# A change to a kernel

A Trainium2 kernel in raw Bass. Each change is traced through the code before it is run; then its result is given, and at the end why.

## The inputs

From the reference program:

~~~python
kernel_name = 'mk_recurrent_d1_jaxref_r4_8e75fa'
~~~

The reference program's inputs, by name, type and shape:

~~~text
L0_attn_x: float32 [8, 1024, 256]
L0_attn_Wq: float32 [256, 256]
L0_attn_Wk: float32 [256, 256]
L0_attn_Wv: float32 [256, 256]
L0_attn_Wo: float32 [256, 256]
L0_attn_rel_emb: float32 [32, 16]
L0_ffn_router_weight: float32 [8, 256]
L0_ffn_gate_up_proj: float32 [8, 512, 256]
L0_ffn_down_proj: float32 [8, 256, 256]
~~~

## The kernel

This version passes the check below. Parts that the changes do not touch are left out, as marked.

~~~python
from contextlib import ExitStack
from types import SimpleNamespace
import concourse.bass as bass
from concourse import mybir
F32 = mybir.dt.float32
BF16 = mybir.dt.bfloat16
I32 = mybir.dt.int32
U32 = mybir.dt.uint32
ALU = mybir.AluOpType
ACT = mybir.ActivationFunctionType
AX = mybir.AxisListType
P = 128
B, S, D = 8, 1024, 256
H, HD = 16, 16
G = 4
NG = H // G
T = S // P
NT = B * T
KD = D // P
E, F = 8, 256
NU = B * NG
EPS = 1e-5
BIG = 1.0e30
LOWEST = -3.0e38
NBUCKET = 32
NREL = 2 * P + P
QCAP = B * S
# ... lines 28 to 33 left out
KROWS = NTERM * HD
MROWS = 3
def ahead(nc, ctx, prefix, shapes):
    tensors = {name: ctx.enter_context(nc.sbuf_tensor(prefix + name, shape, F32))
               for name, shape in shapes.items()}
    return SimpleNamespace(loaded=ctx.enter_context(nc.semaphore(prefix + "loaded")), **tensors)
def phase_a(nc, x, cst, ffn, att, xs, xT_dram, slots_dram, dl_dram, fvec_dram, frow_dram, tab, unused):
    with ExitStack() as ctx:
        def sb(name, shape, dt=F32):
            return ctx.enter_context(nc.sbuf_tensor("a_" + name, shape, dt))
        def sem(name):
            return ctx.enter_context(nc.semaphore("a_" + name))
        ps = ctx.enter_context(nc.psum_tensor("a_ps", [P, 8, 512], F32))
        xb = sb("xb", [P, 2, T, D])
        xn = sb("xn", [P, 2, T, D])
        xT = sb("xT", [P, 2, KD, S])
        wr = sb("wr", [P, KD, E])
        ident = att.ident
        lowerf = sb("lowerf", [P, P])
        lower = sb("lower", [P, P], BF16)
        ones = sb("ones", [P, P], BF16)
        rev = sb("rev", [P, T, E])
        eoff = sb("eoff", [P, T, E])
# ... lines 57 to 78 left out
        slot = sb("slot", [P, 2, 2 * T], U32)
        dl = sb("dl", [P, 2, T])
# ... lines 81 to 88 left out
        tiles = sb("tiles", [1, E])
# ... lines 90 to 94 left out
        x_loaded = [sem(f"x_loaded{n}") for n in range(2)]
        cst_loaded = sem("cst_loaded")
        dve = sem("dve")
        passed = sem("passed")
# ... lines 99 to 131 left out
        block = ctx.enter_context(nc.Block())
        @block.sync
        def _(sp):
            for dst, name in ((wr, "wr"), (ident, "ident"), (lowerf, "lower"),
                              (rev, "rev"), (eoff, "eoff"), (fone, "fone")):
                sp.dma_start(dst[:], cst[name]).then_inc(cst_loaded, 16)
            sp.dma_start(rel[0:NBUCKET, :], cst["rel"]).then_inc(cst_loaded, 16)
            def load(blk, j):
                sp.dma_start(xb[:, j], x[bass.ds(blk * S, S), :].rearrange("(t p) d -> p t d", p=P)
                             ).then_inc(x_loaded[j], 16)
            def store(blk, j):
                sp.wait_ge(xT_ready, blk * 4 + 4)
                sp.dma_start(xT_dram[bass.ds(blk, 1)].rearrange("o p k s -> (o p) k s"),
                             xT[:, j]).then_inc(xT_stored[j], 16)
                sp.wait_ge(slot_ready, blk + 1)
                sp.dma_start(slots_dram[bass.ds(blk, 1)].rearrange("o p s -> (o p) s"),
                             slot[:, j]).then_inc(slot_stored[j], 16)
                sp.dma_start(dl_dram[bass.ds(blk, 1)].rearrange("o p s -> (o p) s"),
                             dl[:, j]).then_inc(slot_stored[j], 16)
            load(0, 0)
            load(1, 1)
            sp.wait_ge(f_ready, 1)
            sp.dma_start(fvec_dram.rearrange("(h c) r -> h c r", c=2), fsb[:]).then_inc(f_stored, 16)
            sp.wait_ge(zero_ready, 1)
            for e in range(E):
                sp.dma_start(xs[DUMMY + e * P:DUMMY + (e + 1) * P, :], zero[:]).then_inc(dummy_done, 16)
            def for_later(blk):
                sp.dma_start(ffn.wgu[:, bass.ds(blk, 1)], cst["wgu"][:, bass.ds(blk, 1)]).then_inc(ffn.loaded, 16)
                sp.dma_start(ffn.wd[:, bass.ds(blk, 1)], cst["wd"][:, bass.ds(blk, 1)]).then_inc(ffn.loaded, 16)
                share = 2 * H // B
                sp.dma_start(frow_dram[bass.ds(blk * share, share)],
                             fvec_dram[bass.ds(blk * share, share), :].unsqueeze(1).to_broadcast([share, P, NREL])
                             ).then_inc(f_stored, 16)
            sp.wait_ge(f_stored, 16)
            with sp.Fori(0, B // 2 - 1) as i:
# ... lines 167 to 209 left out
        def _(act):
            def root(blk):
                act.wait_ge(var_ready, blk + 1)
                nc.scalar.activation(sd[:], var[:], ACT.Sqrt).then_inc(sd_ready, 1)
            root(0)
            def block_(i, j, last):
                blk = i * 2 + j
                if not isinstance(i, int) or i:
                    act.wait_ge(xT_stored[j], i * 16)
                for c in range(4):
                    act.wait_ge(xnT_psum, blk * 4 + c + 1)
                    nc.scalar.copy(xT[:, j, :, c * 256:(c + 1) * 256],
                                   ps[:, c % 2, :].rearrange("p (k s) -> p k s", k=KD)
                                   ).then_inc(xT_ready, 1)
                    if c == 2 and not last:
                        root(blk + 1)
            pairs(act, block_)
# ... lines 227 to 352 left out
        def _(pe):
# ... lines 354 to 358 left out
            def block_(i, j):
# ... lines 360 to 378 left out
                ins.then_inc(lg_psum, 1)
# ... lines 380 to 392 left out
            M.matmul(ps[:, 3, 0:E], ones[:], acum[:, T, :], start=True, stop=True).then_inc(cnt_psum, 1)
def phase_b(nc, cst, ffn, att, frow_dram, xs, ys, tab):
    U = 4
    with ExitStack() as ctx:
        def sb(name, shape, dt=F32):
            return ctx.enter_context(nc.sbuf_tensor("b_" + name, shape, dt))
        def sem(name):
            return ctx.enter_context(nc.semaphore("b_" + name))
        ps = ctx.enter_context(nc.psum_tensor("b_ps", [P, 8, 512], F32))
        xt_ps, gu_ps, ht_ps, y_ps = (ps[:, 2 * n:2 * n + 2] for n in range(4))
        wgu, wd, ident = ffn.wgu, ffn.wd, att.ident
        xt = sb("xt", [P, U, D])
        xT = sb("xT", [P, 2, KD, P])
        th = sb("th", [P, 2, F])
        ga = sb("ga", [P, 2, F])
        h = sb("h", [P, 2, F])
        hT = sb("hT", [P, 2, KD, P])
        y = sb("y", [P, 2, D])
        x_loaded = [sem(f"x_loaded{n}") for n in range(U)]
# ... lines 412 to 414 left out
        th_ready = sem("th_ready")
# ... lines 416 to 432 left out
        block = ctx.enter_context(nc.Block())
        @block.sync
        def _(sp):
            def body(i, j):
                t = i * U + j
                if not fixed(t) or t >= U:
                    sp.wait_ge(xT_psum, t - U + 1)
                row = nc.sync.value_load(tab[0:1, 0, bass.ds(t, 1)], min_val=0, max_val=NROW - P)
                sp.dma_start(xt[:, j, :], xs[bass.ds(row, P), :]).then_inc(x_loaded[j], 16)
            skewed = (frow_dram.rearrange("n p r -> n (p r)")[:, P - 1:P - 1 + P * (NREL - 1)]
                      .rearrange("n (p r) -> n p r", p=P))
            assert NX // U - 2 == 2 * H
            for j in range(U):
                body(0, j)
            for dst, name in ((att.wqkv, "wqkv"), (att.cos, "cos"), (att.sin, "sin")):
                sp.dma_start(dst[:], cst[name]).then_inc(att.loaded, 16)
            with sp.Fori(1, NX // U - 1) as i:
                for j in range(U):
                    body(i, j)
                sp.dma_start(att.bias[:, bass.ds(i - 1, 1), :].rearrange("p o r -> p (o r)"),
                             skewed[bass.ds(i - 1, 1), :, 0:2 * P].rearrange("o p r -> (o p) r")
                             ).then_inc(att.loaded, 16)
            for j in range(U):
                body(NX // U - 1, j)
        @block.gpsimd
        def _(pool):
            def body(i, j):
                t = i * U + j
                pool.wait_ge(y_ready, t + 1)
                pool.dma_start(ys[bass.ds(t * P, P), :], y[:, j % 2, :]).then_inc(y_stored[j % 2], 16)
            loop(pool, body)
            for n in range(2):
                pool.wait_ge(y_stored[n], 16 * (NX // 2))
        @block.tensor
        def _(pe):
            M = nc.tensor
            pe.wait_ge(ffn.loaded, 16 * 2 * E)
            def transpose_x(i, jj):
                t, j = i * U + jj, jj % U
                pe.wait_ge(x_loaded[j], (i + jj // U) * 16 + 16)
                if not fixed(t) or t >= 2:
                    pe.wait_ge(xT_ready, t - 1)
                for k in range(KD):
                    ins = M.transpose(xt_ps[:, j % 2, k * P:(k + 1) * P], xt[:, j, k * P:(k + 1) * P], ident[:])
                ins.then_inc(xT_psum, 1)
            def gate_up(t, j, e):
# ... lines 479 to 481 left out
                for k in range(KD):
                    ins = M.matmul(gu_ps[:, j % 2, :], xT[:, j % 2, k, :],
                                   wgu[:, bass.ds(e, 1), k, :].rearrange("p o n -> p (o n)"),
                                   start=(k == 0), stop=(k == KD - 1))
                ins.then_inc(gu_psum, 1)
            def transpose_h(t, j):
# ... lines 488 to 492 left out
                ins.then_inc(hT_psum, 1)
# ... lines 494 to 504 left out
            def body(i, j):
                t = i * U + j
                if not fixed(t) or t < NX - 1:
                    transpose_x(i, j + 1)
                gate_up(t, j, expert(t))
                if not fixed(t) or t >= 1:
                    transpose_h(t - 1, (j - 1) % U)
                if not fixed(t) or t >= 2:
                    down(t - 2, (j - 2) % U, expert(t - 2))
# ... lines 514 to 526 left out
            def tanh(t, j):
                act.wait_ge(gu_psum, t + 1)
                if not fixed(t) or t >= 2:
                    act.wait_ge(ga_ready, t - 1)
                nc.scalar.activation(th[:, j % 2, :], gu_ps[:, j % 2, 0:F], ACT.Tanh,
                                     scale=0.5).then_inc(th_ready, 1)
# ... lines 533 to 538 left out
            def body(i, j):
                t = i * U + j
                if not fixed(t) or t < NX - 1:
                    copy_x(t + 1, (j + 1) % U)
                tanh(t, j)
                if not fixed(t) or t >= 1:
                    copy_h(t - 1, (j - 1) % U)
# ... lines 546 to 549 left out
        def _(v):
            V = nc.vector
            def swiglu(t, j):
                v.wait_ge(th_ready, t + 1)
                V.scalar_tensor_tensor(out=ga[:, j % 2, :], in0=th[:, j % 2, :], scalar=1.0,
                                       in1=gu_ps[:, j % 2, 0:F], op0=ALU.add, op1=ALU.mult).then_inc(ga_ready, 1)
# ... lines 556 to 558 left out
                V.tensor_tensor(h[:, j % 2, :], gu_ps[:, j % 2, F:2 * F], ga[:, j % 2, :],
                                ALU.mult).then_inc(h_ready, 1)
            def copy_y(i, jj):
# ... lines 562 to 565 left out
                V.tensor_copy(y[:, j % 2, :], y_ps[:, j % 2, 0:D]).then_inc(y_ready, 1)
            def body(i, j):
                t = i * U + j
                swiglu(t, j)
                if not fixed(t) or t >= 2:
                    copy_y(i, j - 2)
# ... lines 572 to 578 stand in the diff
        def sem(name):
            return ctx.enter_context(nc.semaphore("c_" + name))
        ps = ctx.enter_context(nc.psum_tensor("c_ps", [P, 8, 512], F32))
        NS = 3
        st_ps = [ps[:, n, :] for n in range(NS)]
        o_ps = ps[:, 3:5].rearrange("p b n -> p (b n)")
        NR = 3
        ring = [ps[:, 5 + n, :] for n in range(NR)]
        PS = 2 * G
        ident, wqkv, cos, sin = att.ident, att.wqkv, att.cos, att.sin
        tables = att.bias[:].rearrange("p (h c) r -> p h c r", c=2)
        bias, biasT = tables[:, :, 0], tables[:, :, 1]
        xT = sb("xT", [P, KD, S])
        qst = sb("qst", [P, NG, G, S], BF16)
        kst = sb("kst", [P, NG, G, S], BF16)
        vst = sb("vst", [P, NG, T, G, 2 * HD])
# ... lines 595 to 601 stand in the diff
        mx = sb("mx", [P, G * T])
        mpart = [sb(f"mpart{n}", [G * T, P], BF16) for n in range(3)]
        mr = sb("mr", [G * T, P])
        prob = sb("prob", [P, PS, S])
# ... lines 606 to 611 stand in the diff
        passed = sem("passed")
        x_loaded = sem("x_loaded")
# ... lines 614 to 635 left out
        o_ready = sem("o_ready")
        rs_ready = sem("rs_ready")
# ... lines 638 to 643 stand in the diff
            for qt in range(T):
# ... lines 645 to 676 left out
        PROJ_AT = (19, 29, 44, 50)
# ... lines 678 to 683 stand in the diff
            fixed = isinstance(u, int)
            todo = []
            if not fixed or -1 <= u < NU - 1:
                todo += [*zip(MAX_AT, MAXI), (MT_AT, ("mT",))]
            if not fixed or -2 <= u < NU - 2:
# ... lines 689 to 691 left out
            if fixed and u < 0:
                late = [("ring", it) for _, it in todo if it not in QKT + PROJ]
                early = [("ring", it) for _, it in todo if it in QKT + PROJ]
                split = [("p1", c) for c in range(2)] if u > START else []
# ... lines 696 to 731 left out
        def steps(u):
            r = 0
            for st in plan_of(u):
                if st[0] == "ring":
                    st = (*st, r)
                    r += 1
                yield st
        def later(u, n):
            return not isinstance(u, int) or u >= n
        block = ctx.enter_context(nc.Block())
        @block.sync
        def _(sp):
# ... lines 744 to 748 left out
            def load_stacks(u, j):
                for n, ready in enumerate((p0_ready, p1_ready, p2_ready)):
                    sp.wait_ge(ready, u * 2 + 2)
                    sp.dma_start(part_dram[n], part[n][:]).then_inc(part_stored, 16)
                sp.wait_ge(part_stored, u * 48 + 48)
                half = G * HD * S
                for stack, terms, at in ((qst, QTERM, 0), (kst, KTERM, half)):
                    t = 0
                    while t < NTERM:
# ... lines 758 to 761 left out
                        src = bass.AP(tensor=part_dram.tensor, offset=terms[t] * 2 * half + at,
                                      ap=[[step * 2 * half, n], [G * S, HD], [1, G * S]])
                        sp.dma_start(stack[t * HD:(t + n) * HD, j % NG].rearrange("p h s -> p (h s)"),
                                     src).then_inc(stack_loaded[j % 2], 16)
# ... lines 766 to 771 left out
            def store(u, j, b):
                sp.wait_ge(cn_ready, u + 1)
# ... lines 774 to 779 stand in the diff
                    store(u - 1, (j - 1) % NG, i if j else i - 1)
                if QKT[0] in items:
# ... lines 782 to 792 stand in the diff
        @block.tensor
        def _(pe):
            M = nc.tensor
# ... lines 796 to 812 left out
            def proj(i, j, p, bank):
                if p == 0 and j % NG == 0:
                    pe.wait_ge(x_loaded, (i + j // NG) * 16 + 16)
# ... lines 816 to 858 left out
            def back(u):
# ... lines 860 to 862 left out
                ins.then_inc(o_ready, 1)
            def body(u, i, j):
                for st in steps(u):
# ... lines 866 to 873 left out
                    elif st[0] == "ring":
# ... lines 875 to 881 left out
                        elif it[0] == "mT":
                            mT(u + 1, bank)
                        else:
                            maxi(u + 1, i, j + 1, it, bank)
            pe.wait_ge(att.loaded, 16 * NW)
            run(pe, body)
            pv(NU - 1, NG - 1, *PV[-1])
            back(NU - 1)
        @block.vector
        def _(v):
            V = nc.vector
# ... lines 893 to 898 stand in the diff
                bank = bank[:, 0:per * keys].rearrange("p (h k) -> p h k", h=per)
                out = mp[:].rearrange("p (h q) n -> p h q n", h=G)[:, h0:h0 + per, qt, :]
                if kind == "near":
# ... lines 902 to 904 left out
                    else:
                        v.sem_inc(passed, 1)
                    for h in range(per):
                        ins = V.tensor_tensor_reduce(
                            out=bank[:, h, keys - wn:keys], in0=bank[:, h, keys - wn:keys],
                            in1=biasT[:, (j % NG) * G + h0 + h, 2 * P - wn:2 * P],
                            scale=1.0, scalar=LOWEST, op0=ALU.add, op1=ALU.max,
# ... lines 912 to 914 left out
                ins.then_inc(max_done, 1)
# ... lines 916 to 945 left out
            def body(u, i, j):
                for st in steps(u):
                    if st[0] == "piece" and st[2][2] == 0:
                        add_bias(u, j, st[1], *st[2][:2])
                    elif st[0] == "norm":
                        norm(u - 1, i, j - 1)
                    elif st[0] == "ring" and st[1][0] not in ("proj", "qkT"):
                        it, r = st[1:]
                        v.wait_ge(ring_full, ring_no(u, r) + 1)
                        if it[0] == "mT":
                            mT(u + 1, ring[bank_no(u, r)])
                        else:
                            maxi(u + 1, j + 1, it, ring[bank_no(u, r)])
# ... lines 959 to 961 left out
        def _(act):
            def proj(u, j, p, bank):
# ... lines 964 to 966 left out
                nc.scalar.copy(qkf[:, at, :], src[:, :, 0:w]).then_inc(qkf_ready, 1)
                nc.scalar.copy(vst[:, j % NG, at, :, 0:HD],
                               src[:, :, w:w + G * HD].rearrange("p t (h z) -> p t h z", z=HD)).then_inc(v_ready, 1)
            def qkT(u, c, bank):
# ... lines 971 to 973 left out
                nc.scalar.copy(part[0][:, at], bank).then_inc(p0_ready, 1)
                nc.scalar.copy(rest[:, at], bank).then_inc(flat_ready, 1)
# ... lines 976 to 979 left out
            def piece(u, q, kt, h, c, e):
                if h == 0 and c == 0 and (later(u, 1) or kt >= 2):
# ... lines 982 to 984 left out
                else:
# ... lines 986 to 996 stand in the diff
                        copy_o(u - 1)
                    elif st[0] == "p1":
                        second(u + 2, st[1])
                    elif st[0] == "ring" and st[1][0] in ("proj", "qkT"):
                        it, r = st[1:]
                        act.wait_ge(ring_full, ring_no(u, r) + 1)
                        if it[0] == "proj":
# ... lines 1004 to 1009 stand in the diff
        def _(pool):
            nc.gpsimd.memset(vst[:, :, :, :, HD + 1:2 * HD], 0.0).then_inc(vones, 1)
            nc.gpsimd.memset(vst[:, :, :, :, HD:HD + 1], 1.0).then_inc(vones, 1)
            pool.wait_ge(att.loaded, 16 * NW)
            def unit(u):
                wh = G * HD // 2
                def halves(a):
                    return a.rearrange("p t (a z) -> p t a z", a=2)
                for c in range(2):
                    at = slice(4 * c, 4 * c + 4)
                    pool.wait_ge(qkf_ready, u * 4 + (2 * c + 2))
                    if later(u, 1) or c:
                        pool.wait_ge(qk_ready, u * 2 + c)
                    nc.gpsimd.tensor_tensor(ra[:], qkf[:, at, :], cos[:, at, :], ALU.mult).then_inc(rope_step, 1)
                    for o in range(2):
                        to, of = slice(o * wh, (o + 1) * wh), slice((1 - o) * wh, (2 - o) * wh)
                        nc.gpsimd.tensor_tensor(halves(rb[:])[:, :, :, to], halves(qkf[:, at, :])[:, :, :, of],
                                                halves(sin[:, at, :])[:, :, :, to], ALU.mult).then_inc(rope_step, 1)
                    pool.wait_ge(rope_step, u * 6 + (3 * c + 3))
                    nc.gpsimd.tensor_tensor(qk[:, at, :], ra[:], rb[:], ALU.add).then_inc(qk_ready, 1)
                for c in range(2):
                    at = slice(c * 512, (c + 1) * 512)
                    pool.wait_ge(flat_ready, u * 2 + (c + 1))
                    nc.gpsimd.tensor_tensor(rest[:, at], rest[:, at], part[0][:, at],
                                            ALU.subtract).then_inc(rest_ready, 1)
                for c in range(2):
                    at = slice(c * 512, (c + 1) * 512)
# ... lines 1037 to 1216 stand in the diff
    xT_dram = nc.dram_tensor("xT", [B, P, KD, S], F32, kind="Internal").ap()
    slots_dram = nc.dram_tensor("slots", [B, P, 2 * T], U32, kind="Internal").ap()
    dl_dram = nc.dram_tensor("logit_diff", [B, P, T], F32, kind="Internal").ap()
# ... lines 1220 to 1225 stand in the diff
        unused = ctx.enter_context(nc.sbuf_tensor("unused", [P, E], F32))
        with ExitStack() as to_c:
            att = ahead(nc, to_c, "att_", {
                "ident": [P, P],
                "wqkv": [P, KD, NG, 3 * G * HD],
                "cos": [P, T, 2 * G * HD],
                "sin": [P, T, 2 * G * HD],
                "bias": [P, 2 * H, 2 * P],
            })
            with ExitStack() as to_b:
# ... lines 1236 to 1243 stand in the diff
    f32 = np.float32
    inv = (f32(1.0) / np.power(f32(10000.0), np.arange(0, HD, 2, dtype=f32) / f32(HD))).astype(f32)
    ang = np.outer(np.arange(S, dtype=f32), inv).astype(f32)
    cos, sin = np.cos(ang), np.sin(ang)
    c16 = np.concatenate([cos, cos], 1)
    s16 = np.concatenate([-sin, sin], 1)
    scale = f32(1.0 / math.sqrt(HD))
# ... lines 1251 to 1307 left out
~~~

## The check

Each version is built for the chip and then run in the instruction-level simulator with its race detector on. The run must end, and the outputs must be finite and agree with the reference within bounds. A version can fail by a data race, a semaphore race, a deadlock, NaN or inf, wrong values, a read of memory that it has not written, or a refusal by the build. The simulator fills memory that was never written with NaN and refuses most reads of bytes that still belong to an earlier tile.

## Change 1, to the kernel above

~~~diff
--- before.py
+++ after.py
@@ -572,7 +572,7 @@
             loop(v, body)
             copy_y(NX // U, -2)
             copy_y(NX // U, -1)
-def phase_c(nc, att, xT_dram, part_dram, ctx_dram):
+def phase_c(nc, att, xT_dram, part_dram, ctx_dram, slots_dram, dl_dram, unused, ys, gate_dram):
     with ExitStack() as ctx:
         def sb(name, shape, dt=F32):
             return ctx.enter_context(nc.sbuf_tensor("c_" + name, shape, dt))
@@ -595,7 +595,7 @@
         qkf = sb("qkf", [P, T, 2 * G * HD])
         ra = sb("ra", [P, T // 2, 2 * G * HD])
         rb = sb("rb", [P, T // 2, 2 * G * HD])
-        qk = sb("qk", [P, T, 2 * G * HD])
+        qk = qkf
         part = [sb(f"part{n}", [P, S], BF16) for n in range(3)]
         rest = sb("rest", [P, S])
         mp = sb("mp", [P, G * T, 3])
@@ -606,6 +606,20 @@
         oT = sb("oT", [P, S])
         rs = sb("rs", [P, T * G])
         cn = sb("cn", [P, 2, T, G * HD])
+        TU = NT // NU
+        slot = sb("slot", [P, B, 2 * T], U32)
+        yf = sb("yf", [P, B, 2 * T])
+        yg = sb("yg", [P, B, 2 * T])
+        dl = sb("dl", [P, B, T])
+        ex = sb("ex", [P, B, T])
+        w1 = sb("w1", [P, B, T])
+        w2 = sb("w2", [P, B, T])
+        yrow = sb("yrow", [P, NU, 2, TU])
+        yw = sb("yw", [P, NU, 2, TU])
+        row_now = sb("row_now", [P, 2, TU], U32)
+        w_now = sb("w_now", [P, 2, TU])
+        y = sb("y", [P, 2, TU, D])
+        z = sb("z", [P, TU, D])
         kones = sem("kones")
         vones = sem("vones")
         mp_set = sem("mp_set")
@@ -638,6 +652,17 @@
         cn_ready = sem("cn_ready")
         cn_stored = [sem(f"cn_stored{n}") for n in range(2)]
         NW = 3 + 2 * H
+        tab_loaded = sem("tab_loaded")
+        w_step = sem("w_step")
+        y_step = sem("y_step")
+        yrow_ready = sem("yrow_ready")
+        now_ready = sem("now_ready")
+        y_loaded = sem("y_loaded")
+        z_step = sem("z_step")
+        z_ready = sem("z_ready")
+        th_ready = sem("th_ready")
+        g_ready = sem("g_ready")
+        g_stored = sem("g_stored")
         NSTACK = 6
         def max_items():
             out = []
@@ -678,6 +703,7 @@
         MT_AT = 55
         P1_AT = 18
         END_AT = (2, 5, 6)
+        GATE_AT = 40
         START = -3
         assert len(MAX_AT) == NMAX
         def plan(u):
@@ -774,6 +800,8 @@
                 sp.dma_start(ctx_dram[bass.ds(b * S, S), j * G * HD:(j + 1) * G * HD]
                              .rearrange("(t p) d -> p t d", p=P), cn[:, j % 2]).then_inc(cn_stored[j % 2], 16)
             load_x(0)
+            sp.dma_start(slot[:], slots_dram.rearrange("b p s -> p b s")).then_inc(tab_loaded, 16)
+            sp.dma_start(dl[:], dl_dram.rearrange("b p s -> p b s")).then_inc(tab_loaded, 16)
             def body(u, i, j):
                 items = ring_of(u)
                 if later(u, 1):
@@ -782,11 +810,18 @@
                     if later(u, -1):
                         sp.wait_ge(stack_loaded[(j + 1) % 2], (i * 2 + (j + 1) // 2 + 1) * 16 * NSTACK)
                     load_stacks(u + 2, (j + 2) % NG)
+                if later(u, 0):
+                    store_gate(u)
                 if MAXI[0] in items:
                     load_m(u + 1, (j + 1) % NG)
                 if j == 0 and not (isinstance(i, int) and i == B - 1):
                     load_x(i + 1)
+            def store_gate(u):
+                sp.wait_ge(g_ready, u + 1)
+                sp.dma_start(gate_dram[bass.ds(u * TU * P, TU * P), :].rearrange("(t p) d -> p t d", p=P),
+                             z[:]).then_inc(g_stored, 16)
             run(sp, body)
+            sp.wait_ge(g_stored, 16 * NU)
             store(NU - 1, NG - 1, B - 1)
             for n in range(2):
                 sp.wait_ge(cn_stored[n], 16 * (NU // 2))
@@ -893,6 +928,31 @@
             V.memset(mp[:], LOWEST).then_inc(mp_set, 1)
             v.wait_ge(mp_set, 1)
             V.memset(kst[KROWS:KROWS + MROWS].rearrange("p a h s -> p (a h s)"), 1.0).then_inc(kones, 1)
+            v.wait_ge(tab_loaded, 32)
+            V.tensor_copy(yf[:], slot[:]).then_inc(y_step, 1)
+            v.wait_ge(y_step, 1)
+            for e in range(1, E):
+                V.tensor_scalar(yg[:], slot[:], float(e * QCAP), None, ALU.is_ge).then_inc(y_step, 1)
+                v.wait_ge(y_step, 2 * e)
+                V.scalar_tensor_tensor(out=yf[:], in0=yg[:], scalar=unused[:, e - 1:e], in1=yf[:],
+                                       op0=ALU.mult, op1=ALU.subtract, reverse1=True).then_inc(y_step, 1)
+                v.wait_ge(y_step, 2 * e + 1)
+            for c in range(2):
+                V.tensor_copy(yrow[:, :, c, :].rearrange("p (b j) t -> p b j t", b=B),
+                              yf[:, :, c * T:(c + 1) * T].rearrange("p b (j t) -> p b j t", t=TU)
+                              ).then_inc(yrow_ready, 1)
+            v.wait_ge(w_step, 1)
+            V.tensor_scalar(w2[:], ex[:], 1.0, None, ALU.add).then_inc(w_step, 1)
+            v.wait_ge(w_step, 2)
+            V.reciprocal(w2[:], w2[:]).then_inc(w_step, 1)
+            v.wait_ge(w_step, 3)
+            V.tensor_scalar(w1[:], w2[:], 0.5, None, ALU.mult).then_inc(w_step, 1)
+            v.wait_ge(w_step, 4)
+            V.tensor_tensor(w2[:], w1[:], ex[:], ALU.mult).then_inc(w_step, 1)
+            v.wait_ge(w_step, 5)
+            for c, w in enumerate((w1, w2)):
+                V.tensor_copy(yw[:, :, c, :].rearrange("p (b j) t -> p b j t", b=B),
+                              w[:].rearrange("p b (j t) -> p b j t", t=TU)).then_inc(yrow_ready, 1)
             v.wait_ge(att.loaded, 16 * NW)
             def maxi(u, j, it, bank):
                 kind, qt, h0, per, k0, keys = it
@@ -986,11 +1046,16 @@
                     act.wait_ge(st_full, u * NP + q + 1)
                 nc.scalar.activation(prob[:, (kt * G + h) % PS, c:e], st_ps[q % NS][:, 0:e - c],
                                      ACT.Exp).then_inc(exped, 1)
+            def tanh(u):
+                act.wait_ge(z_ready, u + 1)
+                nc.scalar.activation(y[:, 0], z[:], ACT.Tanh, scale=0.5).then_inc(th_ready, 1)
             def copy_o(u):
                 act.wait_ge(pv_done, u * NPV + NPV)
                 nc.scalar.copy(oT[:], o_ps).then_inc(oT_ready, 1)
             def body(u, i, j):
-                for st in steps(u):
+                for n, st in enumerate(steps(u)):
+                    if n == GATE_AT and later(u, 0):
+                        tanh(u)
                     if st[0] == "piece":
                         piece(u, st[1], *st[2])
                     elif st[0] == "last":
@@ -1004,6 +1069,8 @@
                             proj(u + 3, j + 3, it[1], ring[bank_no(u, r)])
                         else:
                             qkT(u + 2, it[1], ring[bank_no(u, r)])
+            act.wait_ge(tab_loaded, 32)
+            nc.scalar.activation(ex[:], dl[:], ACT.Exp).then_inc(w_step, 1)
             run(act, body)
             copy_o(NU - 1)
         @block.gpsimd
@@ -1037,180 +1104,165 @@
                     pool.wait_ge(p1_ready, u * 2 + (c + 1))
                     nc.gpsimd.tensor_tensor(part[2][:, at], rest[:, at], part[1][:, at],
                                             ALU.subtract).then_inc(p2_ready, 1)
-            unit(0)
-            with pool.Fori(1, NU) as u:
+            def gather(u):
+                if later(u, 1):
+                    pool.wait_ge(g_ready, u)
+                nc.gpsimd.tensor_copy(row_now[:], yrow[:, bass.ds(u, 1)].rearrange("p o c t -> p (o c) t")
+                                      ).then_inc(now_ready, 1)
+                nc.gpsimd.tensor_copy(w_now[:], yw[:, bass.ds(u, 1)].rearrange("p o c t -> p (o c) t")
+                                      ).then_inc(now_ready, 1)
+                pool.wait_ge(now_ready, u * 2 + 2)
+                pool.sem_inc(passed, 1)
+                for c in range(2):
+                    for t in range(TU):
+                        nc.gpsimd.indirect_dma_start(
+                            y[:, c, t, :], None, ys[:, :],
+                            bass.IndirectOffsetOnAxis(ap=row_now[:, c, t:t + 1], axis=0)
+                        ).then_inc(y_loaded, 16)
+            def gate(u, half):
+                if half == 0:
+                    pool.wait_ge(y_loaded, u * (16 * 2 * TU) + 16 * 2 * TU)
+                    nc.gpsimd.tensor_tensor(y[:].rearrange("p c t d -> p (c t) d"), y[:].rearrange("p c t d -> p (c t) d"),
+                                            w_now[:].rearrange("p c t -> p (c t)").unsqueeze(2)
+                                            .to_broadcast([P, 2 * TU, D]), ALU.mult).then_inc(z_step, 1)
+                    pool.wait_ge(z_step, u * 2 + 1)
+                    if later(u, 1):
+                        pool.wait_ge(g_stored, u * 16)
+                    nc.gpsimd.tensor_tensor(z[:], y[:, 0], y[:, 1], ALU.add).then_inc(z_ready, 1)
+                else:
+                    pool.wait_ge(th_ready, u + 1)
+                    nc.gpsimd.tensor_tensor(y[:, 1], y[:, 0], z[:], ALU.mult).then_inc(z_step, 1)
+                    pool.wait_ge(z_step, u * 2 + 2)
+                    nc.gpsimd.tensor_tensor(z[:], z[:], y[:, 1], ALU.add).then_inc(g_ready, 1)
+            AHEAD = 3
+            for u in range(AHEAD):
                 unit(u)
-def phase_d(nc, x, cst, ctx_dram, ys, slots_dram, dl_dram, unused, out):
+            pool.wait_ge(yrow_ready, 4)
+            gather(0)
+            unit(AHEAD)
+            gate(0, 0)
+            gate(0, 1)
+            with pool.Fori(1, NU - AHEAD) as u:
+                gather(u)
+                unit(u + AHEAD)
+                gate(u, 0)
+                gate(u, 1)
+            for u in range(NU - AHEAD, NU):
+                gather(u)
+                gate(u, 0)
+                gate(u, 1)
+def phase_d(nc, x, cst, ident, ctx_dram, gate_dram, out):
     with ExitStack() as ctx:
         def sb(name, shape, dt=F32):
             return ctx.enter_context(nc.sbuf_tensor("d_" + name, shape, dt))
         def sem(name):
             return ctx.enter_context(nc.semaphore("d_" + name))
-        ps = ctx.enter_context(nc.psum_tensor("d_ps", [P, 8, 512], F32))
-        ident = sb("ident", [P, P])
+        ps = ctx.enter_context(nc.psum_tensor("d_ps", [P, 4, 512], F32))
         wo = sb("wo", [P, KD, D])
-        slot = sb("slot", [P, B, 2 * T], U32)
-        yf = sb("yf", [P, B, 2 * T])
-        yg = sb("yg", [P, B, 2 * T])
-        yi = sb("yi", [P, B, 2 * T], U32)
-        dl = sb("dl", [P, B, T])
-        ex = sb("ex", [P, B, T])
-        den = sb("den", [P, B, T])
-        w1 = sb("w1", [P, B, T])
-        w2 = sb("w2", [P, B, T])
         cx = sb("cx", [P, 2, T, D])
         xr = sb("xr", [P, 2, T, D])
-        y1 = sb("y1", [P, 2, T, D])
-        y2 = sb("y2", [P, 2, T, D])
+        g2 = sb("g2", [P, 2, T, D])
         cT = sb("cT", [P, 2, D])
-        fa = sb("fa", [P, 2, D])
-        fb = sb("fb", [P, 2, D])
-        th = sb("th", [P, 2, D])
-        fc = sb("fc", [P, 2, D])
         fd = sb("fd", [P, 2, D])
         ob = sb("ob", [P, 2, T, D])
         cst_loaded = sem("cst_loaded")
-        w_ready = sem("w_ready")
-        w_step = sem("w_step")
-        y_step = sem("y_step")
-        yi_ready = sem("yi_ready")
         c_loaded = [sem(f"c_loaded{n}") for n in range(2)]
-        x_loaded = [sem(f"x_loaded{n}") for n in range(2)]
-        y_loaded = [sem(f"y_loaded{n}") for n in range(2)]
         cT_psum = sem("cT_psum")
         cT_ready = sem("cT_ready")
         s_psum = sem("s_psum")
-        fa_ready = sem("fa_ready")
-        fb_ready = sem("fb_ready")
-        th_ready = sem("th_ready")
-        fc_ready = sem("fc_ready")
         fd_ready = sem("fd_ready")
         o_ready = sem("o_ready")
         o_stored = [sem(f"o_stored{n}") for n in range(2)]
         block = ctx.enter_context(nc.Block())
-        def old(b, n):
-            return not isinstance(b, int) or b >= n
+        def later(i, n):
+            return not isinstance(i, int) or i >= n
+        def tiles(eng, body):
+            for j in range(2):
+                for t in range(T):
+                    body(0, j, t)
+            with eng.Fori(1, B // 2 - 1) as i:
+                for j in range(2):
+                    for t in range(T):
+                        body(i, j, t)
+            for j in range(2):
+                for t in range(T):
+                    body(B // 2 - 1, j, t)
         @block.sync
         def _(sp):
-            sp.dma_start(ident[:], cst["ident"]).then_inc(cst_loaded, 16)
             sp.dma_start(wo[:], cst["wo"]).then_inc(cst_loaded, 16)
-            sp.dma_start(slot[:], slots_dram.rearrange("b p s -> p b s")).then_inc(cst_loaded, 16)
-            sp.dma_start(dl[:], dl_dram.rearrange("b p s -> p b s")).then_inc(cst_loaded, 16)
-            for b in range(B):
-                j = b % 2
-                if b >= 2:
-                    sp.wait_ge(cT_psum, (b - 1) * T)
-                    sp.wait_ge(o_ready, (b - 1) * T)
-                rows = slice(b * S, (b + 1) * S)
-                sp.dma_start(cx[:, j], ctx_dram[rows, :].rearrange("(t p) d -> p t d", p=P)).then_inc(c_loaded[j], 16)
-                sp.dma_start(xr[:, j], x[rows, :].rearrange("(t p) d -> p t d", p=P)).then_inc(x_loaded[j], 16)
-                if b >= 1:
-                    sp.wait_ge(o_ready, b * T)
-                    sp.dma_start(out[(b - 1) * S:b * S, :].rearrange("(t p) d -> p t d", p=P),
-                                 ob[:, 1 - j]).then_inc(o_stored[1 - j], 16)
-            sp.wait_ge(o_ready, B * T)
-            sp.dma_start(out[(B - 1) * S:B * S, :].rearrange("(t p) d -> p t d", p=P),
-                         ob[:, (B - 1) % 2]).then_inc(o_stored[(B - 1) % 2], 16)
-            for n in range(2):
-                sp.wait_ge(o_stored[n], 16 * (B // 2))
-        @block.gpsimd
-        def _(pool):
-            pool.wait_ge(yi_ready, 1)
-            for b in range(B):
-                if b >= 2:
-                    pool.wait_ge(fb_ready, (b - 1) * T)
-                for t in range(T):
-                    for c, y in ((0, y1), (1, y2)):
-                        nc.gpsimd.indirect_dma_start(
-                            y[:, b % 2, t, :], None, ys[:, :],
-                            bass.IndirectOffsetOnAxis(ap=yi[:, b, c * T + t:c * T + t + 1], axis=0)
-                        ).then_inc(y_loaded[b % 2], 16)
+            def load(b, j):
+                rows = bass.ds(b * S, S)
+                for dst, src in ((cx, ctx_dram), (g2, gate_dram), (xr, x)):
+                    sp.dma_start(dst[:, j], src[rows, :].rearrange("(t p) d -> p t d", p=P)).then_inc(c_loaded[j], 16)
+            def store(b, j):
+                sp.wait_ge(o_ready, b * T + T)
+                sp.dma_start(out[bass.ds(b * S, S), :].rearrange("(t p) d -> p t d", p=P),
+                             ob[:, j]).then_inc(o_stored[j], 16)
+            load(0, 0)
+            load(1, 1)
+            with sp.Fori(0, B // 2 - 1) as i:
+                for j in range(2):
+                    store(i * 2 + j, j)
+                    load(i * 2 + j + 2, j)
+            for j in range(2):
+                store(B - 2 + j, j)
+            for j in range(2):
+                sp.wait_ge(o_stored[j], 16 * (B // 2))
         @block.tensor
         def _(pe):
             M = nc.tensor
-            pe.wait_ge(cst_loaded, 64)
-            def tile(i, b, t):
-                pass
-            for b in range(B):
-                pe.wait_ge(c_loaded[b % 2], 16 * (b // 2 + 1))
-                for t in range(T):
-                    i = b * T + t
-                    if i >= 2:
-                        pe.wait_ge(cT_ready, i - 1)
-                    for k in range(KD):
-                        ins = M.transpose(ps[:, i % 2, k * P:(k + 1) * P], cx[:, b % 2, t, k * P:(k + 1) * P], ident[:])
-                    ins.then_inc(cT_psum, 1)
-                    pe.wait_ge(cT_ready, i + 1)
-                    if i >= 2:
-                        pe.wait_ge(fd_ready, i - 1)
-                    for k in range(KD):
-                        ins = M.matmul(ps[:, 2 + i % 2, 0:D], cT[:, i % 2, k * P:(k + 1) * P], wo[:, k, :],
-                                       start=(k == 0), stop=(k == KD - 1))
-                    ins.then_inc(s_psum, 1)
+            pe.wait_ge(cst_loaded, 16)
+            def transpose(i, j, t):
+                n = (i * 2 + j) * T + t
+                if t == 0:
+                    pe.wait_ge(c_loaded[j % 2], i * 48 + (48 if j < 2 else 96))
+                if later(i, 1) or j or t >= 2:
+                    pe.wait_ge(cT_ready, n - 1)
+                for k in range(KD):
+                    ins = M.transpose(ps[:, t % 2, k * P:(k + 1) * P], cx[:, j % 2, t, k * P:(k + 1) * P], ident[:])
+                ins.then_inc(cT_psum, 1)
+            def project(i, j, t):
+                n = (i * 2 + j) * T + t
+                pe.wait_ge(cT_ready, n + 1)
+                if later(i, 1) or j or t >= 2:
+                    pe.wait_ge(fd_ready, n - 1)
+                for k in range(KD):
+                    ins = M.matmul(ps[:, 2 + t % 2, 0:D], cT[:, t % 2, k * P:(k + 1) * P], wo[:, k, :],
+                                   start=(k == 0), stop=(k == KD - 1))
+                ins.then_inc(s_psum, 1)
+            def body(i, j, t):
+                if not (isinstance(i, int) and i == B // 2 - 1 and j == 1 and t == T - 1):
+                    transpose(i, *((j, t + 1) if t < T - 1 else (j + 1, 0)))
+                project(i, j, t)
+            transpose(0, 0, 0)
+            tiles(pe, body)
         @block.scalar
         def _(act):
-            act.wait_ge(cst_loaded, 64)
-            nc.scalar.activation(ex[:], dl[:], ACT.Exp).then_inc(w_step, 1)
-            for i in range(NT):
-                act.wait_ge(cT_psum, i + 1)
-                if i >= 2:
-                    act.wait_ge(s_psum, i - 1)
-                nc.scalar.copy(cT[:, i % 2, :], ps[:, i % 2, 0:D]).then_inc(cT_ready, 1)
-                act.wait_ge(fb_ready, i + 1)
-                if i >= 2:
-                    act.wait_ge(fc_ready, i - 1)
-                nc.scalar.activation(th[:, i % 2, :], fb[:, i % 2, :], ACT.Tanh, scale=0.5).then_inc(th_ready, 1)
+            def body(i, j, t):
+                n = (i * 2 + j) * T + t
+                act.wait_ge(cT_psum, n + 1)
+                if later(i, 1) or j or t >= 2:
+                    act.wait_ge(s_psum, n - 1)
+                nc.scalar.copy(cT[:, t % 2, :], ps[:, t % 2, 0:D]).then_inc(cT_ready, 1)
+            tiles(act, body)
         @block.vector
         def _(v):
             V = nc.vector
-            v.wait_ge(cst_loaded, 64)
-            V.tensor_copy(yf[:], slot[:]).then_inc(y_step, 1)
-            v.wait_ge(y_step, 1)
-            for e in range(1, E):
-                V.tensor_scalar(yg[:], slot[:], float(e * QCAP), None, ALU.is_ge).then_inc(y_step, 1)
-                v.wait_ge(y_step, 2 * e)
-                V.scalar_tensor_tensor(out=yf[:], in0=yg[:], scalar=unused[:, e - 1:e], in1=yf[:],
-                                       op0=ALU.mult, op1=ALU.subtract, reverse1=True).then_inc(y_step, 1)
-                v.wait_ge(y_step, 2 * e + 1)
-            V.tensor_copy(yi[:], yf[:]).then_inc(yi_ready, 1)
-            v.wait_ge(w_step, 1)
-            V.tensor_scalar(den[:], ex[:], 1.0, None, ALU.add).then_inc(w_step, 1)
-            v.wait_ge(w_step, 2)
-            V.reciprocal(den[:], den[:]).then_inc(w_step, 1)
-            v.wait_ge(w_step, 3)
-            V.tensor_scalar(w1[:], den[:], 0.5, None, ALU.mult).then_inc(w_step, 1)
-            v.wait_ge(w_step, 4)
-            V.tensor_tensor(w2[:], w1[:], ex[:], ALU.mult).then_inc(w_step, 1)
-            v.wait_ge(w_step, 5)
-            def mix(i):
-                b, t = i // T, i % T
+            def body(i, j, t):
+                n = (i * 2 + j) * T + t
                 if t == 0:
-                    v.wait_ge(y_loaded[b % 2], 32 * T * (b // 2 + 1))
-                    v.wait_ge(x_loaded[b % 2], 16 * (b // 2 + 1))
-                V.tensor_scalar(fa[:, i % 2, :], y1[:, b % 2, t, :], w1[:, b, t:t + 1], None,
-                                ALU.mult).then_inc(fa_ready, 1)
-                v.wait_ge(fa_ready, i + 1)
-                V.scalar_tensor_tensor(out=fb[:, i % 2, :], in0=y2[:, b % 2, t, :], scalar=w2[:, b, t:t + 1],
-                                       in1=fa[:, i % 2, :], op0=ALU.mult, op1=ALU.add).then_inc(fb_ready, 1)
-            def gate(i):
-                b, t = i // T, i % T
-                v.wait_ge(th_ready, i + 1)
-                V.scalar_tensor_tensor(out=fc[:, i % 2, :], in0=th[:, i % 2, :], scalar=1.0,
-                                       in1=fb[:, i % 2, :], op0=ALU.add, op1=ALU.mult).then_inc(fc_ready, 1)
-                v.wait_ge(fc_ready, i + 1)
-                v.wait_ge(s_psum, i + 1)
-                V.tensor_tensor(fd[:, i % 2, :], ps[:, 2 + i % 2, 0:D], fc[:, i % 2, :],
+                    v.wait_ge(c_loaded[j], i * 48 + 48)
+                v.wait_ge(s_psum, n + 1)
+                if later(i, 1) or j or t >= 2:
+                    v.wait_ge(o_ready, n - 1)
+                V.tensor_tensor(fd[:, t % 2, :], ps[:, 2 + t % 2, 0:D], g2[:, j, t, :],
                                 ALU.mult).then_inc(fd_ready, 1)
-                v.wait_ge(fd_ready, i + 1)
-                if t == 0 and b >= 2:
-                    v.wait_ge(o_stored[b % 2], 16 * (b // 2))
-                V.scalar_tensor_tensor(out=ob[:, b % 2, t, :], in0=fd[:, i % 2, :], scalar=0.5,
-                                       in1=xr[:, b % 2, t, :], op0=ALU.mult, op1=ALU.add).then_inc(o_ready, 1)
-            for i in range(NT + 1):
-                if i < NT:
-                    mix(i)
-                if i:
-                    gate(i - 1)
+                v.wait_ge(fd_ready, n + 1)
+                if t == 0 and later(i, 1):
+                    v.wait_ge(o_stored[j], i * 16)
+                V.scalar_tensor_tensor(out=ob[:, j, t, :], in0=fd[:, t % 2, :], scalar=0.5,
+                                       in1=xr[:, j, t, :], op0=ALU.mult, op1=ALU.add).then_inc(o_ready, 1)
+            tiles(v, body)
 def build(nc, x, cst, out):
     xs = nc.dram_tensor("queue_x", [NROW, D], F32, kind="Internal").ap()
     ys = nc.dram_tensor("tiles_y", [NX * P, D], F32, kind="Internal").ap()
@@ -1220,6 +1272,7 @@
     fvec_dram = nc.dram_tensor("bias_by_distance", [2 * H, NREL], F32, kind="Internal").ap()
     frow_dram = nc.dram_tensor("bias_rows", [2 * H, P, NREL], F32, kind="Internal").ap()
     part_dram = nc.dram_tensor("parts", [3, P, S], BF16, kind="Internal").ap()
+    gate_dram = nc.dram_tensor("gate", [B * S, D], F32, kind="Internal").ap()
     ctx_dram = nc.dram_tensor("context", [B * S, D], F32, kind="Internal").ap()
     with ExitStack() as ctx:
         tab = ctx.enter_context(nc.sbuf_tensor("tile_table", [1, 2, NX], I32))
@@ -1236,8 +1289,8 @@
                 ffn = ahead(nc, to_b, "ffn_", {"wgu": [P, E, KD, 2 * F], "wd": [P, E, KD, D]})
                 phase_a(nc, x, cst, ffn, att, xs, xT_dram, slots_dram, dl_dram, fvec_dram, frow_dram, tab, unused)
                 phase_b(nc, cst, ffn, att, frow_dram, xs, ys, tab)
-            phase_c(nc, att, xT_dram, part_dram, ctx_dram)
-        phase_d(nc, x, cst, ctx_dram, ys, slots_dram, dl_dram, unused, out)
+            phase_c(nc, att, xT_dram, part_dram, ctx_dram, slots_dram, dl_dram, unused, ys, gate_dram)
+            phase_d(nc, x, cst, att.ident, ctx_dram, gate_dram, out)
 def shape_constants():
     import math
     import numpy as np
~~~

### Trace

1. Hunks in order.
   - `phase_c` gains arguments for slots, logits, `unused`, `ys` and `gate_dram`.
   - `qk = qkf` aliases two [P, 8, 128] F32 tiles.
   - New SBUF tiles run from `slot` to `z`; new semaphores run from `tab_loaded` to `g_stored`; `GATE_AT = 40` is added.
   - Sync loads the tables and runs `store_gate(u)` after `load_stacks(u + 2)`.
   - Vector computes `yrow`, `yw`, `w1` and `w2` before its body.
   - Scalar computes `ex`, and runs `tanh(u)` at step 40 of body u.
   - GpSimd goes from `unit(0)`..`unit(NU-1)` to units interleaved with `gather` and `gate`, with `AHEAD = 3`.
   - `phase_d` is rewritten around `g2`, reuses `ident`, and uses 4 PSUM banks.
   - `build` adds `gate_dram` and moves `phase_d` inside the `to_c` stack.

2. Sizes: NT = 64, NU = 32, TU = 2. From `NX // U - 2 == 2 * H`, NX = 136. Phase C bytes per partition:
   - ahead tiles: 512+6144+4096+4096+32768 = 47616
   - xT, qst, kst, vst: 8192+32768+32768+16384 = 90112
   - qkf, ra, rb, part, rest: 18432
   - mp, mx, mpart, mr: 1792
   - prob 32768; oT, rs, cn 8320
   - tile table and `unused`: 1120
   - new tiles: slot, yf, yg 1536; dl, ex, w1, w2 1024; yrow, yw 1024; row and weight 32; y 4096; z 2048, giving 9760

   The sum is 209920 bytes, against about 208 KiB = 212992 usable on the Trainium skill's SBUF page. It fits by about 3,000 bytes, small padding aside.

3. Does the alias `qk = qkf` lose data within `unit`? Per chunk, `ra` and `rb` both read `qkf[:, at]`. `pool.wait_ge(rope_step, u * 6 + (3 * c + 3))` covers all three multiplies before `qk[:, at]` is written, and chunk 1 touches other rows. Safe inside the unit.

4. Can Scalar's `proj` for unit u+3 overwrite rows that the PE still transposes for u+2? Scalar's own `qkT(u + 2)` copies wait on `ring_full`, which means those transposes are done. `second(u + 2)` at `P1_AT = 18` depends on both copies, and the first entry of `PROJ_AT` is 19. In the steady state the order therefore holds on Scalar. Lines 964 to 966 and the start-up ordering are left out.

5. Vector preamble: `w_step` goes 1 (Scalar's exp), then 2, 3, 4, 5, each waited. `y_step` goes 1, then 2e and 2e+1. `yrow_ready` reaches 4 after four copies, and the pool waits for 4 before `gather(0)`. The preamble waits only on `tab_loaded` 32 and on Scalar's exp, which stands before `run(act, body)`. No cycle arises there.

6. `gather(0)`: `row_now` and `w_now` are written, then `now_ready` 2 is waited. Four indirect DMAs add 64, and `gate(0, 0)` waits for 64. For u = 1 the wait `g_ready >= 1` precedes overwriting `row_now`; that gate already waited for all loads, so index reads and `y` reuse are ordered. GpSimd operands are all in SBUF, and issuing indirect DMA from GpSimd is the legal route.

7. Which Scalar work does each unit on the pool need? `unit(n)` waits `qkf_ready` up to 4n+4, then `flat_ready` at 2n+1 and 2n+2, then `p1_ready`. The increment of `flat_ready` is Scalar's `nc.scalar.copy(rest[:, at], bank).then_inc(flat_ready, 1)` inside `qkT`. Scalar's body u calls `qkT(u + 2, ...)` and `proj(u + 3, ...)`. With `START = -3` and the guard `-2 <= u < NU - 2`:
   - body -3: `proj(0)`
   - body -2: `qkT(0)`, `proj(1)`; `flat_ready` reaches 2
   - body -1: `qkT(1)`, `proj(2)`; `flat_ready` reaches 4
   - body 0: `qkT(2)`, `proj(3)`; `flat_ready` reaches 6
   - body 1: `qkT(3)`; `flat_ready` reaches 7 and 8

8. Pool at the start: units 0, 1 and 2 run. `unit(2)` needs `flat_ready` 6 and `p1_ready` 6, which Scalar gives in body 0 by about position 18. Then come `yrow_ready` 4 and `gather(0)`, both fine. Next is `unit(3)`, and only after it `gate(0, 0)`.

9. Can `unit(3)` finish? It needs `qkf_ready` 16 and then `flat_ready` 7. The latter comes only from Scalar's body 1. Can Scalar reach body 1? In body 0, at `n == GATE_AT` with `later(0, 0)` true, it calls `tanh(0)`, which begins `act.wait_ge(z_ready, u + 1)`, that is `z_ready >= 1`.

10. Who raises `z_ready`? Only `nc.gpsimd.tensor_tensor(z[:], y[:, 0], y[:, 1], ALU.add).then_inc(z_ready, 1)` in `gate(0, 0)`, which stands after `unit(3)` in pool program order. The cycle is: Scalar at `tanh(0)` waits for the pool's `gate(0, 0)`; the pool sits in `unit(3)` waiting for `flat_ready` 7; that is Scalar work in body 1, behind `tanh(0)`. Depending on how positions map to steps, the pool may stop even earlier, on `qkf_ready` 16, since some projections stand at 44 and 50.

11. Could step 40 never occur in body 0? `plan` is partly unseen, but `MT_AT = 55` and `PROJ_AT` up to 50 place items well past 40. If it were never reached, `th_ready` would never rise and `gate(0, 1)` would hang on `pool.wait_ge(th_ready, u + 1)`. Either reading stops.

12. Sync adds a second dependence: `store_gate(0)` waits `g_ready >= 1` before `load_m(1)`. It is blocked by the same cycle and offers no way out. The middle trips have the same shape: `gate(u)` sits behind `unit(u + 3)`, which needs body u+1, while `tanh(u)` is in body u.

13. Phase D briefly. `c_loaded[j]` receives 48 per block. `transpose` waits `i * 48 + 48`, or +96 with `j = 2`, consistent with three loads per block. `store` then `load` waits `o_ready` for the whole block, which follows `s_psum` and both Vector reads, so reuse of `cx`, `g2` and `xr` is ordered. `ident` remains allocated inside `to_c`. Banks 0-1 and 2-3 alternate under `cT_ready` and `fd_ready`. No fault found there, and execution does not arrive.

14. Weighing: space fits, the alias holds on the visible order, and the preamble counts agree. The cycle between Scalar's `tanh(0)` and the pool's `unit(3)` is certain on every schedule, because both queues are in order. The forecast is a deadlock during body 0 of phase C.

Verdict before the run: it deadlocks (chance of passing: 4 in 100).

### Result

The version deadlocked.

~~~text
DeadlockException: Deadlock detected!
simulate(): machine quiescent with 62 timeline(s) still parked — deadlock:
  core 0 I-10756: parked on SemWait { wait: SyncWait { sync_type: semaphore, id: 190, ant_name: Some("c_z_ready"), wait_mode: sem_ge_imm, wait_value: Some(1), wait_reg: None }, receive_overhead_ns: 8 }
  core 0 I-12888: parked on SemWait { wait: SyncWait { sync_type: semaphore, id: 156, ant_name: Some("c_qkf_ready"), wait_mode: sem_ge_imm, wait_value: Some(14), wait_reg: None }, receive_overhead_ns: 8 }
[cut]
~~~

## Trying a fix

Step 10 found this cycle: `z_ready` 1 is Scalar's `tanh(0)`; `qkf_ready` 14 is 3 * 4 + 2, chunk 0 of the pool's `unit(3)`. `AHEAD = 2` puts only `unit(u + 2)` before `gate(u)`; `tanh(u)` at body's end surely follows that unit's Scalar work.

~~~diff
--- before.py
+++ after.py
@@ -704,5 +704,4 @@
         P1_AT = 18
         END_AT = (2, 5, 6)
-        GATE_AT = 40
         START = -3
         assert len(MAX_AT) == NMAX
@@ -1054,7 +1053,5 @@
                 nc.scalar.copy(oT[:], o_ps).then_inc(oT_ready, 1)
             def body(u, i, j):
-                for n, st in enumerate(steps(u)):
-                    if n == GATE_AT and later(u, 0):
-                        tanh(u)
+                for st in steps(u):
                     if st[0] == "piece":
                         piece(u, st[1], *st[2])
@@ -1070,4 +1067,6 @@
                         else:
                             qkT(u + 2, it[1], ring[bank_no(u, r)])
+                if later(u, 0):
+                    tanh(u)
             act.wait_ge(tab_loaded, 32)
             nc.scalar.activation(ex[:], dl[:], ACT.Exp).then_inc(w_step, 1)
@@ -1135,5 +1134,5 @@
                     pool.wait_ge(z_step, u * 2 + 2)
                     nc.gpsimd.tensor_tensor(z[:], z[:], y[:, 1], ALU.add).then_inc(g_ready, 1)
-            AHEAD = 3
+            AHEAD = 2
             for u in range(AHEAD):
                 unit(u)
~~~

`unit(u + 2)` needs `qkT` and `second` of body u, both now ahead of `tanh(u)`. The loop and tail still cover all 32 units and gates, and no space is added. `store_gate(u)` and the `load_m(u + 1)` behind it come later, yet before body u + 1 needs them, likely without a cycle. The alias of `qk` and left-out start-up order remain the main risk. Chance of passing: 77 in 100.

The patched version passed the check.

The run confirms the cure as a whole: the deadlock is gone and the outputs agree, in the simulator only, as the patched version was not run on a chip. `AHEAD = 2` and the moved `tanh(u)` were not tested apart, so the move may be more order than needed. It gives up the tanh at step 40, inside the body. The forecast's "likely without a cycle" rested on left-out lines; the run bears it out.

## Why change 1 failed

The deciding rule comes from the code: a queue stopped at a wait cannot issue the increment behind it. Before the change the pool ran only the units, and Scalar had no `tanh(u)` to wait for a gate, so no such handshake could close a cycle. The Trainium skill's page on debugging hangs names unsatisfiable semaphore waits as a hang cause, so a chip would hang too.

The trace in hindsight. The forecast was right. Steps 9 and 10 decided it. Step 10 misplaces the pool: "the pool sits in `unit(3)` waiting for `flat_ready` 7". It stood at an earlier wait of that unit. The hedge in step 10, "even earlier, on `qkf_ready` 16", names the chunk 1 value; chunk 0 waits for 14. The `flat_ready` edge is real but lies behind the reported one.

The result settles the doubt in step 11: step 40 of body 0 is reached. The `qkf_ready` hedge leaned on the unprinted plan. The space sum of 209920 recounts correctly. The patched version passes with the `qk = qkf` alias and the new `phase_d` in place, in line with steps 3, 4 and 13.

To carry over. When work is placed on one in-order queue ahead of a handshake, list every semaphore value that work waits for. Check that its producer does not issue those increments behind its own wait for that handshake.
